# A change to a kernel

A Trainium2 kernel in Tile. Each change is traced through the code before it is run; then its result is given, and at the end why.

## The inputs

From the reference program:

~~~python
kernel_name = 'mk_prb_d1_jaxref_r8_c9dc63'
_drawn_inputs = setup_inputs
def setup_inputs(seed: int=0):
    np.random.seed(seed)
    _w = jnp.asarray
    def _L0_attn_setup():
        import jax, jax.numpy as jnp
        import numpy as np
        HEADS = 16
        SCALE = 8.0
        EPS = 1e-12
        def _l2norm(t):
            n = jnp.sqrt(jnp.sum(t * t, axis=-1, keepdims=True))
            return t / jnp.maximum(n, EPS)
        key = jax.random.key(seed)
        k0, k1, k2, k3, k4 = jax.random.split(key, 5)
        b, n, d = (1, 512, 128)
        w_scale = 1.0 / np.sqrt(d)
        return {'x': jax.random.normal(k0, (b, n, d), dtype=jnp.float32), 'Wq': jax.random.normal(k1, (d, d), dtype=jnp.float32) * w_scale, 'Wk': jax.random.normal(k2, (d, d), dtype=jnp.float32) * w_scale, 'Wv': jax.random.normal(k3, (d, d), dtype=jnp.float32) * w_scale, 'Wo': jax.random.normal(k4, (d, d), dtype=jnp.float32) * w_scale}
    _L0_attn_in = _L0_attn_setup()
    def _L0_ffn_setup():
        import jax, jax.numpy as jnp
        import numpy as np
        B, S, H, M, E, K = (4, 256, 128, 512, 8, 2)
        key = jax.random.key(seed)
        ks = jax.random.split(key, 6)
        x = jax.random.normal(ks[0], (B, S, H), dtype=jnp.float32)
        Wr = jax.random.normal(ks[1], (E, H), dtype=jnp.float32) * (1.0 / np.sqrt(H))
        W1 = jax.random.normal(ks[2], (E, M, H), dtype=jnp.float32) * np.sqrt(2.0 / (H + M))
        b1 = jax.random.normal(ks[3], (E, M), dtype=jnp.float32) * 1e-06
        W2 = jax.random.normal(ks[4], (E, H, M), dtype=jnp.float32) * np.sqrt(2.0 / (H + M))
        b2 = jax.random.normal(ks[5], (E, H), dtype=jnp.float32) * 1e-06
        return {'x': x, 'Wr': Wr, 'W1': W1, 'b1': b1, 'W2': W2, 'b2': b2}
    _L0_ffn_in = _L0_ffn_setup()
    _d = {'L0_attn_x': _L0_attn_in['x'], 'L0_attn_Wq': _L0_attn_in['Wq'], 'L0_attn_Wk': _L0_attn_in['Wk'], 'L0_attn_Wv': _L0_attn_in['Wv'], 'L0_attn_Wo': _L0_attn_in['Wo'], 'L0_ffn_Wr': _L0_ffn_in['Wr'], 'L0_ffn_W1': _L0_ffn_in['W1'], 'L0_ffn_b1': _L0_ffn_in['b1'], 'L0_ffn_W2': _L0_ffn_in['W2'], 'L0_ffn_b2': _L0_ffn_in['b2']}
    _x0 = _d['L0_attn_x']
    _d['L0_attn_x'] = jax.random.normal(jax.random.fold_in(jax.random.key(seed), 1), (16, 512, 128), dtype=_x0.dtype)
    del _x0
    return _d
def setup_inputs(seed=0):
    import zlib
    import numpy as np
    out = dict(_drawn_inputs(seed))
    spreads = {}
    factors = {}
    for name, (base, spread) in spreads.items():
        noise = np.random.default_rng([zlib.crc32(name.encode()), seed]).standard_normal(out[name].shape)
        drawn = base * np.exp(spread * noise) if base else spread * noise
        out[name] = jnp.asarray(drawn.astype(out[name].dtype))
    for name, factor in factors.items():
        out[name] = (out[name] * factor).astype(out[name].dtype)
    return out
~~~

## The kernel

This version passes the check below.

~~~python
from contextlib import ExitStack
from types import SimpleNamespace
import concourse.bass as bass
import concourse.tile as tile
from concourse import mybir
from concourse.bass import ts
from concourse.masks import make_identity
from concourse._compat import with_exitstack
F32 = mybir.dt.float32
I32 = mybir.dt.int32
AF = mybir.ActivationFunctionType
ALU = mybir.AluOpType
AX = mybir.AxisListType
PSUM = bass.MemoryType.PSUM
HEADS = 16
SCALE = 8.0
L2_EPS = 1e-12
LN_EPS = 1e-5
@with_exitstack
def attention_moe_kernel(
    ctx: ExitStack,
    tc: tile.TileContext,
    x: bass.AP,
    wq: bass.AP,
    wk: bass.AP,
    wv: bass.AP,
    wo: bass.AP,
    wrT: bass.AP,
    w1T: bass.AP,
    b1T: bass.AP,
    w2T: bass.AP,
    b2: bass.AP,
    out: bass.AP,
):
    nc = tc.nc
    B, S, D = x.shape
    E = wrT.shape[1]
    M = w1T.shape[2]
    P = 128
    NC = S // P
    NM = M // P
    DH = D // HEADS
    VW = 12
    TB = 32
    NQKV = 3 * D
    NG = 4
    GB = 4
    LAG = 2
    PAIR = 5
    PER = NG // 2 * PAIR
    T = B * S
    NT = B * NC
    BT = 2 * P
    NB = 2 * T // BT + E - 1
    NR = 3
    NFILL = -(-NB * BT // (P * NR))
    SLOTS = NFILL * P * NR
    ROW = D + 4
    FIRST = B - 2
    AHEAD = (FIRST - 1) // 2
    const = ctx.enter_context(tc.tile_pool(name="const", bufs=1))
    keep = ctx.enter_context(tc.tile_pool(name="keep", bufs=1))
    x_sb = []
    def load_x(b):
        t = keep.tile([P, NC, D], F32, tag=f"x{b}", name=f"x{b}")
        nc.sync.dma_start(t, x[b].rearrange("(c p) d -> p c d", p=P))
        x_sb.append(t)
    wall = const.tile([P, NQKV], F32, name="wall")
    wr_sb = const.tile([P, 32], F32, name="wr_sb")
    wo_sb = const.tile([P, D], F32, name="wo_sb")
    b1_sb = const.tile([P, E, NM], F32, name="b1_sb")
    nc.vector.memset(wr_sb, 0.0)
    nc.scalar.dma_start(wr_sb[:, :E], wrT)
    for n, w in enumerate((wq, wk, wv)):
        nc.scalar.dma_start(wall[:, n * D : (n + 1) * D], w)
    nc.scalar.dma_start(wo_sb, wo)
    nc.scalar.dma_start(b1_sb, b1T)
    for b in range(B):
        load_x(b)
    dram = ctx.enter_context(
        tc.tile_pool(name="dram", bufs=1, space=bass.MemoryType.DRAM)
    )
    slots = dram.tile([SLOTS, ROW], F32, name="slots")
    results = dram.tile([2 * T, D], F32, name="results")
    ident = const.tile([P, P], F32, name="ident")
    make_identity(nc, ident)
    hm4 = const.tile([P, NG, P // (NG * DH)], F32, name="hm4")
    nc.gpsimd.memset(hm4, 1.0)
    for sign, base in ((1, 0), (-1, DH - 1)):
        nc.gpsimd.affine_select(
            out=hm4,
            in_=hm4,
            compare_op=ALU.is_ge,
            fill=0.0,
            base=base,
            pattern=[[-sign * DH, NG], [-sign * NG * DH, P // (NG * DH)]],
            channel_multiplier=sign,
        )
    hmask = const.tile([P, NG], F32, name="hmask")
    nc.vector.tensor_reduce(hmask, hm4, AX.X, ALU.add)
    causal = const.tile([P, P], F32, name="causal")
    nc.gpsimd.memset(causal, 1.0)
    nc.gpsimd.affine_select(
        out=causal, in_=causal, compare_op=ALU.is_ge, fill=0.0, base=0,
        pattern=[[1, P]], channel_multiplier=-1,
    )
    tri = const.tile([P, E, E], F32, name="tri")
    nc.gpsimd.memset(tri, 1.0)
    nc.gpsimd.affine_select(
        out=tri,
        in_=tri,
        compare_op=ALU.is_gt,
        fill=0.0,
        base=0,
        pattern=[[1, E], [-1, E]],
        channel_multiplier=0,
    )
    xnT2 = [
        keep.tile([P, 2, S], F32, tag=f"xnT{b}", name=f"xnT{b}") for b in range(0, B, 2)
    ]
    xnT = [xnT2[b // 2][:, b % 2] for b in range(B)]
    pos = keep.tile([P, 2, NT], I32, name="pos")
    bexp = keep.tile([P, NB], F32, name="bexp")
    bexp_i = keep.tile([P, NB], I32, name="bexp_i")
    bias1 = keep.tile([P, NB, NM], F32, name="bias1")
    pool = lambda name, bufs, **kw: ctx.enter_context(
        tc.tile_pool(name=name, bufs=bufs, **kw)
    )
    p1 = pool("p1", 1)
    p2 = pool("p2", 2)
    sm = pool("sm", 2)
    exp_p = pool("exp_p", 4)
    ps_sim = pool("ps_sim", 3, space=PSUM)
    ps_av = pool("ps_av", 1, space=PSUM)
    ps_m = pool("ps_m", 1, space=PSUM)
    av = ps_av.tile([P, S], F32, name="av")
    nc.vector.memset(av, 0.0)
    def misc(name):
        return ps_m.tile([P, 512], F32, tag="misc", name=name)
    def SIM(name):
        return ps_sim.tile([P, 2, S], F32, tag="sim", name=name)[:, 0]
    vaugs = [
        p1.tile([P, NC, HEADS, VW], F32, tag=f"vaug{n}", name=f"vaug{n}") for n in range(2)
    ]
    rctx = ExitStack()
    rs = rctx.enter_context(tc.tile_pool(name="rs", bufs=1))
    rows_all = rs.tile([P, NT, ROW], F32, name="rows")
    rows = [rows_all[:, b * NC : (b + 1) * NC] for b in range(B)]
    lg = rs.tile([P, NT, E], F32, name="lg")
    wsel = rs.tile([P, 2, NT], F32, name="wsel")
    sels = [rs.tile([P, NT, E], F32, tag=f"sel{k}", name=f"sel{k}") for k in range(2)]
    st = rs.tile([P, NT, 6], F32, name="st")
    rstd = rs.tile([P, NT], F32, name="rstd")
    shift = rs.tile([P, NT], F32, name="shift")
    ones = rs.tile([P, P], F32, name="ones")
    upper = rs.tile([P, P], F32, name="upper")
    iota_b = rs.tile([P, NB], F32, name="iota_b")
    steps_bt = rs.tile([P, T // BT], F32, name="steps_bt")
    back_e = rs.tile([P, E], F32, name="back_e")
    def scratch(name, n):
        return rs.tile([P, NB * E], F32, tag="scratch", name=name, bufs=2)[:, :n]
    def stats(b):
        for c in range(NC):
            nc.vector.bn_stats(st[:, b * NC + c], x_sb[b][:, c])
    def newton(y, var, t, steps=3):
        for _ in range(steps):
            nc.vector.tensor_mul(t, y, y)
            nc.vector.tensor_mul(t, t, var)
            nc.vector.scalar_tensor_tensor(y, t, 1.5, y, ALU.add, ALU.mult)
    def guess(y, var):
        nc.vector.tensor_scalar(
            y.bitcast(I32), var.bitcast(I32), -0.5, float(0x5F3759DF), ALU.mult, ALU.add
        )
        nc.vector.tensor_single_scalar(var, var, -0.5, ALU.mult)
    def scales(b0, b1, root):
        cols = slice(b0 * NC, b1 * NC)
        n = (b1 - b0) * NC
        have = {}
        even, odd = st[:, cols, 1], st[:, cols, 4]
        def variance():
            dif = have["dif"] = sm.tile([P, n], F32, tag="dif", name=f"dif{b0}")
            var = have["var"] = sm.tile([P, n], F32, tag="var", name=f"var{b0}")
            nc.vector.tensor_sub(dif, even, odd)
            nc.vector.tensor_mul(var, dif, dif)
            nc.vector.scalar_tensor_tensor(
                var, var, D / 4.0, st[:, cols, 2], ALU.mult, ALU.add
            )
            nc.vector.tensor_add(var, var, st[:, cols, 5])
            nc.vector.tensor_scalar(var, var, 1.0 / D, LN_EPS, ALU.mult, ALU.add)
            if root:
                nc.scalar.activation(var, var, AF.Sqrt)
        def first():
            guess(rstd[:, cols], have["var"])
            newton(rstd[:, cols], have["var"], have["dif"], 1)
        def second():
            newton(rstd[:, cols], have["var"], have["dif"], 2)
        def shifts():
            if root:
                nc.vector.reciprocal(rstd[:, cols], have["var"])
            dif = have["dif"]
            nc.vector.tensor_add(dif, even, odd)
            nc.vector.scalar_tensor_tensor(
                shift[:, cols], dif, -0.5, rstd[:, cols], ALU.mult, ALU.mult
            )
        return [variance, shifts] if root else [variance, first, second, shifts]
    def normalise(b, engines):
        for c, engine in enumerate(engines):
            i = b * NC + c
            to, what = rows[b][:, c, :D], x_sb[b][:, c]
            by, less = rstd[:, i : i + 1], shift[:, i : i + 1]
            if engine is nc.scalar:
                nc.scalar.activation(to, what, AF.Identity, bias=less, scale=by)
            elif engine is nc.vector:
                nc.vector.tensor_scalar(to, what, by, less, ALU.mult, ALU.add)
            else:
                on_pool(nc.gpsimd.tensor_scalar, to, what, by, less, ALU.mult, ALU.add)
    def turn_x(b, bank, copy):
        for c in range(NC):
            nc.tensor.transpose(bank[:, ts(c, P)], rows[b][:, c, :D], ident)
        copy(xnT[b], bank)
    turned = {}
    def logits(b0):
        lt = misc(f"lt{b0}")
        for g in range(GB):
            nc.tensor.matmul(
                lt[32 * g : 32 * g + 32], wr_sb, xnT[b0 + g], start=True, stop=True
            )
        ltT = turned[b0] = scratch(f"ltT{b0}", S)
        nc.vector.tensor_copy(ltT, lt)
    def turn_logits(b0):
        ltT = turned.pop(b0)
        pt = misc(f"lg{b0}")
        for c in range(NC):
            nc.tensor.transpose(pt[:, ts(c, P)], ltT[:, ts(c, P)], ident)
        nc.vector.tensor_copy(
            lg[:, b0 * NC : (b0 + GB) * NC].rearrange("p (g c) e -> p c g e", g=GB),
            pt.rearrange("p (c g w) -> p c g w", g=GB, w=32)[:, :, :, :E],
        )
    def route():
        three = [P, NT, E]
        wide = lambda t: t.unsqueeze(2).to_broadcast(three)
        tops = [rs.tile([P, NT], F32, name=f"mx{k}") for k in range(2)]
        at = rs.tile([P, NT], F32, name="at")
        have = {}
        def per_expert(name):
            return scratch(name, NT * E).rearrange("p (n e) -> p n e", e=E)
        def best(k):
            seen = have["rest"] if k else lg
            nc.vector.tensor_reduce(tops[k], seen, AX.X, ALU.max)
            val = have["val"] = per_expert(f"val{k}")
            nc.vector.tensor_tensor(val, seen, wide(tops[k]), ALU.is_equal)
        def pick(k):
            val = have["val"]
            nc.vector.tensor_mul(val, val, back_e.unsqueeze(1).to_broadcast(three))
            nc.vector.tensor_reduce(at, val, AX.X, ALU.max)
        def mark(k):
            nc.vector.tensor_tensor(sels[k], have["val"], wide(at), ALU.is_equal)
            if not k:
                nc.vector.tensor_scalar(
                    rows_all[:, :, D + 1], at, -1.0, float(E), ALU.mult, ALU.add
                )
                rest = have["rest"] = per_expert("rest")
                nc.vector.scalar_tensor_tensor(
                    rest, sels[0], -3.0e38, lg, ALU.mult, ALU.add
                )
        def weights():
            pr = have["pr"] = per_expert("pr")
            nc.vector.tensor_sub(pr, lg, wide(tops[0]))
            for k in range(2):
                nc.vector.tensor_sub(wsel[:, k], tops[k], tops[0])
        def exps():
            nc.scalar.activation(have["pr"], have["pr"], AF.Exp)
            nc.scalar.activation(wsel, wsel, AF.Exp)
        def shares():
            sums = have["sums"] = rs.tile([P, NT], F32, name="sums")
            each = sums.unsqueeze(1).to_broadcast([P, 2, NT])
            nc.vector.tensor_reduce(sums, have["pr"], AX.X, ALU.add)
            nc.vector.reciprocal(sums, sums)
            nc.vector.tensor_mul(wsel, wsel, each)
        def gates():
            sums = have["sums"]
            nc.vector.tensor_add(sums, wsel[:, 0], wsel[:, 1])
            nc.vector.reciprocal(sums, sums)
            nc.vector.tensor_mul(rows_all[:, :, D + 2], wsel[:, 0], sums)
            nc.vector.tensor_sub(wsel[:, 1], wsel[:, 1], wsel[:, 0])
            nc.vector.tensor_mul(rows_all[:, :, D + 3], wsel[:, 1], sums)
        picks = [lambda f=f, k=k: f(k) for k in range(2) for f in (best, pick, mark)]
        return picks + [weights, exps, shares, gates]
    def place():
        have = {}
        def per_expert(name, n=NT):
            return scratch(name, n * E).rearrange("p (n e) -> p n e", e=E)
        def new(name, shape):
            return rs.tile(shape, F32, tag=name, name=name)
        def taken():
            both = have["both"] = per_expert("both")
            nc.vector.tensor_add(both, sels[0], sels[1])
        def count():
            counted = misc("counted")
            cnt = have["cnt"] = new("cnt", [NT, E])
            for e in range(E):
                nc.tensor.matmul(
                    counted[:NT, e : e + 1], have["both"][:, :, e], ones[:, 0:1],
                    start=True, stop=True,
                )
            nc.vector.tensor_copy(cnt, counted[:NT, :E])
        def total():
            total = misc("total")
            nc.tensor.matmul(total[:, :E], ones[:NT], have["cnt"], start=True, stop=True)
            tot = have["tot"] = new("tot", [P, E])
            nc.vector.tensor_copy(tot, total[:, :E])
        def starts():
            many = T // BT
            more = scratch("more", E * many).rearrange("p (e n) -> p e n", n=many)
            nblk, start, end = (new(n, [P, E]) for n in ("nblk", "start", "end"))
            nc.vector.tensor_tensor(
                more,
                have["tot"].unsqueeze(2).to_broadcast([P, E, many]),
                steps_bt.unsqueeze(1).to_broadcast([P, E, many]),
                ALU.is_gt,
            )
            nc.vector.tensor_reduce(nblk, more, AX.X, ALU.add)
            sq = new("sq", [P, E, E])
            nc.vector.tensor_mul(sq, tri, nblk.unsqueeze(1).to_broadcast([P, E, E]))
            nc.vector.tensor_reduce(start, sq, AX.X, ALU.add)
            nc.vector.tensor_add(end, start, nblk)
            nc.vector.tensor_single_scalar(start, start, float(BT), ALU.mult)
            have.update(start=start, end=end)
        def earlier():
            have["early"] = per_expert("early")[:NT]
            nc.vector.tensor_mul(
                have["early"],
                have["cnt"].unsqueeze(1).to_broadcast([NT, NT, E]),
                upper[:NT, :NT].unsqueeze(2).to_broadcast([NT, NT, E]),
            )
        def slot():
            ahead = misc("ahead").rearrange("p (n e) -> p n e", e=E)
            nc.tensor.matmul(ahead, upper, have["both"], start=True, stop=False)
            nc.tensor.matmul(ahead, ones[:NT], have["early"], start=False, stop=True)
            have["slot"] = per_expert("slot")
            nc.vector.tensor_add(
                have["slot"], ahead,
                have["start"].unsqueeze(1).to_broadcast([P, NT, E]),
            )
        def choose(k):
            mine = per_expert(f"mine{k}")
            at = new("slot_k", [P, NT])
            nc.vector.tensor_mul(mine, have["slot"], sels[k])
            nc.vector.tensor_reduce(at, mine, AX.X, ALU.add)
            nc.vector.tensor_copy(pos[:, k], at)
            if k:
                sends.extend(
                    lambda k=k, i=i: send(k, i) for i in range(NT) for k in range(2)
                )
        def ended():
            past = have["past"] = per_expert("past", NB)
            nc.vector.tensor_tensor(
                past,
                iota_b.unsqueeze(2).to_broadcast([P, NB, E]),
                have["end"].unsqueeze(1).to_broadcast([P, NB, E]),
                ALU.is_ge,
            )
        def owners():
            nc.vector.tensor_reduce(bexp, have["past"], AX.X, ALU.add)
            nc.vector.tensor_scalar_min(bexp, bexp, float(E - 1))
            nc.vector.tensor_copy(bexp_i, bexp)
        def own():
            have["own"] = per_expert("own", NB)
            nc.vector.tensor_tensor(
                have["own"],
                bexp.unsqueeze(2).to_broadcast([P, NB, E]),
                iota_b[:, :E].unsqueeze(1).to_broadcast([P, NB, E]),
                ALU.is_equal,
            )
        def bias(m):
            have["part"] = per_expert(f"part_m{m}", NB)
            nc.vector.tensor_mul(
                have["part"], have["own"],
                b1_sb[:, :, m].unsqueeze(1).to_broadcast([P, NB, E]),
            )
        def biased(m):
            nc.vector.tensor_reduce(bias1[:, :, m], have["part"], AX.X, ALU.add)
        return [
            taken, count, total, starts, earlier, slot, lambda: choose(0), lambda: choose(1)
        ], [ended, owners, own] + [
            lambda f=f, m=m: f(m) for m in range(NM) for f in (bias, biased)
        ]
    sends = []
    issued = [None, []]
    def on_pool(op, *args, sent=False, **kw):
        with ExitStack() as order:
            if issued[0] is not None:
                order.enter_context(tc.issue_after(issued[0].ins))
            if not sent:
                for dma in issued[1]:
                    order.enter_context(tc.issue_after(dma.ins))
            ins = op(*args, **kw)
        if sent:
            issued[1].append(ins)
        else:
            issued[:] = [ins, []]
        return ins
    def send(k, i):
        dma = on_pool(
            nc.gpsimd.indirect_dma_start,
            slots[:, :],
            bass.IndirectOffsetOnAxis(ap=pos[:, k, i : i + 1], axis=0),
            rows[i // NC][:, i % NC],
            None,
            sent=True,
        )
        apart(dma, "sent")
    def apart(ins, group):
        tc.declare_no_dep(ins.ins, group=group, reason="rows of their own")
        tc.add_to_no_dep_group(group, ins.ins)
    W1, W2, W3 = P, 2 * P, 3 * P
    stages, sums_of = [], []
    for r in range(0, NG, 2):
        stages += [
            ((r, 0, 0),), ((r, 1, 0), (r, 3, W3)), ((r, 2, 0), (r + 1, 2, W2)),
            ((r + 1, 0, 0),), ((r + 1, 1, 0), (r + 1, 3, W3)),
        ]
        n = len(stages) - PAIR
        sums_of += [
            ((n, 0),), ((n + 1, 0), (n + 1, 1)), ((n + 2, 0),),
            ((n + 3, 0), (n + 2, 1)), ((n + 4, 0), (n + 4, 1)),
        ]
    live, plan = {}, {}
    ON_DVE = (1, 4, 6, 9)
    def at_stage(t, step):
        plan.setdefault(t, []).append(step)
    def prep(b):
        t0 = PER * b
        s = live[b] = {}
        s["vaug"] = vaugs[b % 2]
        def proj(c, bank=misc):
            if not c:
                s["qkv"] = p2.tile([P, NC, NQKV], F32, tag="qkv", name=f"qkv{b}")
            pp = bank(f"proj{b}_{c}")
            nc.tensor.matmul(
                pp[:, :NQKV], xnT[b][:, ts(c, P)], wall, start=True, stop=True
            )
            nc.scalar.copy(s["qkv"][:, c], pp[:, :NQKV])
        heads = lambda t: t.rearrange("p c (h d) -> p c h d", d=DH)
        def squares(c):
            if not c:
                s["qkn"] = p1.tile([P, NC, 2 * D], F32, tag="qkn", name=f"qkn{b}")
            qk = s["qkv"][:, c, : 2 * D]
            on_pool(nc.gpsimd.tensor_mul, s["qkn"][:, c], qk, qk)
        def values(c):
            on_pool(
                nc.gpsimd.tensor_copy,
                s["vaug"][:, c : c + 2, :, 0:DH],
                heads(s["qkv"][:, c : c + 2, 2 * D : 3 * D]),
            )
        n = NC * 2 * HEADS
        def sums():
            s["ss"] = sm.tile([P, n], F32, tag="ss", name=f"ss{b}", bufs=1)
            nc.vector.tensor_reduce(
                s["ss"].rearrange("p (c h) -> p c h", c=NC), heads(s["qkn"]), AX.X, ALU.add
            )
        def root_now(meanwhile):
            s["rn"] = sm.tile([P, n], F32, tag="rn", name=f"rn{b}", bufs=1)
            nc.vector.tensor_scalar_max(s["ss"], s["ss"], L2_EPS * L2_EPS)
            nc.scalar.activation(s["ss"], s["ss"], AF.Sqrt)
            meanwhile()
            nc.vector.reciprocal(s["rn"], s["ss"])
        def root_start():
            s["rn"] = sm.tile([P, n], F32, tag="rn", name=f"rn{b}", bufs=1)
            nc.vector.tensor_scalar_max(s["ss"], s["ss"], L2_EPS * L2_EPS)
            guess(s["rn"], s["ss"])
        def root_step():
            t = sm.tile([P, n], F32, tag="t", name=f"t{b}")
            newton(s["rn"], s["ss"], t, 1)
        def scale():
            nc.vector.tensor_mul(
                heads(s["qkn"]),
                heads(s["qkv"][:, :, : 2 * D]),
                s["rn"].rearrange("p (c h) -> p c h", c=NC).unsqueeze(3).to_broadcast(
                    [P, NC, 2 * HEADS, DH]
                ),
            )
        def turn_q():
            pt = misc(f"qt{b}")
            for c in range(NC):
                nc.tensor.transpose(pt[:, ts(c, P)], s["qkn"][:, c, :D], ident)
            s["qT"] = p2.tile([P, S], F32, tag="qT", name=f"qT{b}")
            nc.vector.tensor_copy(s["qT"], pt)
        def turn_k(bank=misc):
            pt = bank(f"kt{b}")
            for c in range(NC):
                nc.tensor.transpose(pt[:, ts(c, P)], s["qkn"][:, c, D:], ident)
            s["kr"] = p1.tile([P, S], F32, tag="turned", name=f"kr{b}")
            nc.vector.tensor_copy(s["kr"], pt)
        def alone(r):
            if not r:
                s["kT"] = p2.tile([P, NG, S], F32, tag="kT", name=f"kT{b}")
            nc.vector.tensor_scalar_mul(s["kT"][:, r], s["kr"], hmask[:, r : r + 1])
        if not b:
            return SimpleNamespace(
                proj=proj, squares=squares, values=values, sums=sums, root_now=root_now,
                scale=scale, turn_q=turn_q, turn_k=turn_k, alone=alone,
            )
        times = (-18, -17, -14, -11) if b > 1 else (-11, -11, -10, -9)
        for c, t in enumerate(times):
            at_stage(t0 + t, lambda c=c: proj(c, SIM if t0 + t < 0 and c else misc))
        for t, step in (
            (-11, lambda: squares(0)), (-11, lambda: squares(1)),
            (-10 + (b == 1), lambda: squares(2)), (-9 + (b == 1), lambda: squares(3)),
            (-8, lambda: values(0)),
            (-7, lambda: values(2)), (-7, sums), (-7, root_start), (-7, root_step),
            (-6, root_step), (-5, root_step), (-4, scale), (-3, turn_q), (-2, turn_k),
            (-2, lambda: alone(0)), (-1, lambda: alone(1)), (0, lambda: alone(2)),
            (b != B - 1, lambda: alone(3)),
        ):
            at_stage(t0 + t, step)
    def scores(b, n):
        s = live[b]
        halves = [
            ps_sim.tile([P, 2, S], F32, tag="sim", name=f"sim{b}_{n}_{h}")
            for h in range(2)
        ]
        for r, j, col in stages[n]:
            for g in range(NG):
                group = slice(32 * g, 32 * g + 32)
                nc.tensor.matmul(
                    halves[g // 2][:, g % 2, col : col + (NC - j) * P],
                    s["kT"][group, r, ts(j, P)],
                    s["qT"][group, j * P :],
                    start=True,
                    stop=True,
                )
        ex = s[n] = exp_p.tile([P, NG, S], F32, tag="ex", name=f"ex{b}_{n}")
        for h, half in enumerate(halves):
            nc.scalar.activation(ex[:, 2 * h : 2 * h + 2], half, AF.Exp, scale=SCALE)
        cols = [col for _, _, col in stages[n]]
        step = (cols[-1] - cols[0] or S) // P
        diag = ex.rearrange("p g (j q) -> p g j q", q=P)[:, :, ::step]
        masks.append((diag, n in ON_DVE and not router and b < FIRST, step == 3))
    def mask(diag, on_dve, apart):
        many = diag.shape[2]
        if on_dve:
            nc.vector.tensor_mul(
                diag, diag,
                causal.unsqueeze(1).unsqueeze(1).to_broadcast([P, NG, many, P]),
            )
            return
        apart = apart or many == 1
        for part in [diag[:, :, i] for i in range(many)] if apart else [diag]:
            on_pool(
                nc.gpsimd.affine_select,
                out=part, in_=part, compare_op=ALU.is_ge, fill=0.0, base=0,
                pattern=[[0, NG], [1, P]] if apart else [[0, NG], [0, 2], [1, P]],
                channel_multiplier=-1,
            )
    def weigh(b, n):
        s = live[b]
        last = n % PAIR in (2, 4)
        for i, (m, part) in enumerate(sums_of[n]):
            r, j, col = stages[m][part]
            for g in range(NG):
                nc.tensor.matmul(
                    av[32 * g : 32 * g + VW, j * P :],
                    s["vaug"][:, j, NG * g + r],
                    s[m][:, g, col : col + (NC - j) * P],
                    start=(j == 0),
                    stop=last and i == len(sums_of[n]) - 1,
                )
        if last:
            if not r:
                s["mid"] = p1.tile([P, NG, S], F32, tag="mid", name=f"mid{b}")
            nc.vector.transpose(s["mid"][:, r], av)
    NB32 = S // TB
    def finish(b):
        t0 = PER * b + PER + LAG
        s = live[b]
        cols = lambda t: t.rearrange("p r (c v) -> p r c v", v=TB)
        def product(r0, r1):
            if not r0:
                s["den"] = sm.tile([P, NG, NB32], F32, tag="den", name=f"den{b}", bufs=1)
                s["o"] = p1.tile([P, NB32, NG, DH], F32, tag="o", name=f"o{b}")
            den, mid = s["den"][:, r0:r1], cols(s["mid"])[:, r0:r1]
            nc.vector.reciprocal(den, mid[:, :, :, DH])
            nc.vector.tensor_mul(
                s["o"][:, :, r0:r1],
                mid[:, :, :, :DH].rearrange("p r c d -> p c r d"),
                den.rearrange("p r c -> p c r").unsqueeze(3).to_broadcast(
                    [P, NB32, r1 - r0, DH]
                ),
            )
        def turn():
            s["oT"] = p1.tile([P, S], F32, tag="turned", name=f"oT{b}")
            nc.vector.transpose(s["oT"], s["o"].rearrange("p c r d -> p (c r d)"))
        def wout():
            po = misc(f"po{b}")
            for c in range(NC):
                nc.tensor.matmul(
                    po[:, ts(c, P)], s["oT"][:, ts(c, P)], wo_sb, start=True, stop=True
                )
            xb = x_sb[b].rearrange("p c d -> p (c d)")
            nc.vector.tensor_add(xb, po, xb)
            store(b)
            if b == B - 1:
                stored.pop(b)()
            del live[b]
        if b == B - 1:
            at_stage(t0 - PAIR, lambda: product(0, 2))
            at_stage(t0 - 1, lambda: product(2, NG))
        else:
            at_stage(t0 - 1, lambda: product(0, NG))
        for n, step in ((0, turn), (2, wout)):
            at_stage(t0 + n, step)
        if b >= FIRST:
            late.append((0, b))
    ep, late = {}, []
    def fetch(i):
        e = nc.sync.value_load(bexp_i[0:1, i : i + 1], min_val=0, max_val=E - 1)
        xg = ep["w_p"].tile([P, 2, ROW], F32, tag="xg", name=f"xg{i}")
        both = xnT2[i % AHEAD]
        w1, w2 = both[:, 0], both[:, 1].rearrange("p (m d) -> p m d", d=D)
        bb = ep["w_p"].tile([P, D], F32, tag="bb", name=f"bb{i}")
        nc.sync.dma_start(
            xg, slots[i * BT : (i + 1) * BT].rearrange("(c p) w -> p c w", p=P)
        )
        nc.sync.dma_start(w1, w1T[:, bass.ds(e, 1)].rearrange("p a m -> p (a m)"))
        nc.sync.dma_start(
            both[:, 1], w2T[:, bass.ds(e, 1)].rearrange("p a m d -> p (a m d)")
        )
        nc.sync.dma_start(bb, b2[bass.ds(e, 1)].to_broadcast([P, D]))
        return dict(xg=xg, w1=w1, w2=w2, bb=bb)
    def turn_rows(i, s):
        pt = misc(f"xgt{i}")
        for c in range(2):
            nc.tensor.transpose(pt[:, ts(c, P)], s["xg"][:, c, :D], ident)
        s["xgT"] = ep["g_p"].tile([P, BT], F32, tag="xgT", name=f"xgT{i}")
        nc.vector.tensor_copy(s["xgT"], pt[:, :BT])
        s["to"] = ep["y_p"].tile([P, 2], I32, tag="to", name=f"to{i}")
        nc.vector.scalar_tensor_tensor(
            s["to"], s["xg"][:, :, D + 1], bexp[:, i : i + 1], s["xg"][:, :, D],
            ALU.not_equal, ALU.add,
        )
        s["gate"] = ep["y_p"].tile([P, 2], F32, tag="gate", name=f"gate{i}")
        nc.vector.scalar_tensor_tensor(
            s["gate"], s["xg"][:, :, D + 1], bexp[:, i : i + 1], s["xg"][:, :, D + 3],
            ALU.not_equal, ALU.mult,
        )
        nc.vector.tensor_add(s["gate"], s["gate"], s["xg"][:, :, D + 2])
    def hidden(i, s):
        half = ps_sim.tile([P, 2, S], F32, tag="sim", name=f"ph{i}")
        ph = half.rearrange("p a (b s) -> p (a b) s", s=BT)
        for m in range(NM):
            nc.tensor.matmul(ph[:, m], s["w1"][:, ts(m, P)], s["xgT"], start=True, stop=True)
        s["gT"] = ep["g_p"].tile([P, NM, BT], F32, tag="gT", name=f"gT{i}")
        for m in range(NM):
            nc.scalar.activation(
                s["gT"][:, m], ph[:, m], AF.Gelu, bias=bias1[:, i, m : m + 1]
            )
    def mix(i, s):
        py = av.rearrange("p (c d) -> p c d", d=D)
        for c in range(2):
            for m in range(NM):
                nc.tensor.matmul(
                    py[:, c], s["gT"][:, m, ts(c, P)], s["w2"][:, m],
                    start=(m == 0), stop=(m == NM - 1),
                )
        y = ep["y_p"].tile([P, 2, D], F32, tag="y", name=f"y{i}")
        nc.vector.tensor_add(
            y, py[:, :2], s["bb"].unsqueeze(1).to_broadcast([P, 2, D])
        )
        nc.vector.tensor_mul(y, y, s["gate"].unsqueeze(2).to_broadcast([P, 2, D]))
        for c in range(2):
            apart(
                on_pool(
                    nc.gpsimd.indirect_dma_start,
                    results[:, :],
                    bass.IndirectOffsetOnAxis(ap=s["to"][:, c : c + 1], axis=0),
                    y[:, c],
                    None,
                    bounds_check=2 * T - 1,
                    oob_is_err=False,
                    sent=True,
                ),
                "results",
            )
    got = []
    def first_blocks():
        for name, bufs in (("w_p", AHEAD), ("g_p", 2), ("y_p", 6)):
            ep[name] = ctx.enter_context(tc.tile_pool(name=name, bufs=bufs))
        for i in range(AHEAD - 1):
            got.append(fetch(i))
        turn_rows(0, got[0])
    def experts():
        for i in range(NB):
            hidden(i, got[i])
            if i == NB - 1:
                scores(FIRST, 0)
                pending.append((FIRST, 0))
            else:
                turn_rows(i + 1, got[i + 1])
            if i < LAG:
                weigh(*pending.pop(0))
            else:
                mix(i - 1, got[i - 1])
            if i == LAG - 1:
                for n in range(LAG - 1):
                    mix(n, got[n])
            if i % 5 == 4 and i // 5 <= PER:
                for step in plan.pop(PER * FIRST + i // 5, []):
                    step()
            n = i + AHEAD - 1
            if n < NB:
                got.append(fetch(n))
        mix(NB - 1, got[NB - 1])
        late[:0] = [(PER * FIRST + 6, n) for n in range(FIRST)]
        bring(0)
        bring(1)
    brought = {}
    def bring(b):
        yt = ep["g_p"].tile([P, NC, 2, D], F32, tag="yt", name=f"yt{b}", bufs=3)
        nc.sync.dma_start(
            yt,
            results[2 * S * b : 2 * S * (b + 1)].rearrange(
                "(c p k) d -> p c k d", p=P, k=2
            ),
        )
        brought[b] = yt
    ready, stored = set(), {}
    def combine(b):
        if b + 2 < B:
            bring(b + 2)
        yt = brought.pop(b)
        for k in range(2):
            nc.vector.tensor_add(x_sb[b], x_sb[b], yt[:, :, k])
        store(b)
        for n in list(stored)[: 0 if b < PAIR else 1 if b + 2 < B else 4]:
            stored.pop(n)()
    def store(b):
        if b in ready:
            stored[b] = lambda: nc.sync.dma_start(
                out[b].rearrange("(c p) d -> p c d", p=P), x_sb[b]
            )
        ready.add(b)
    ctx.enter_context(
        tc.manual_schedule(
            engines={
                mybir.EngineType.PE, mybir.EngineType.SP,
                mybir.EngineType.DVE, mybir.EngineType.Activation,
            }
        )
    )
    nc.gpsimd.memset(ones, 1.0)
    nc.gpsimd.affine_select(
        out=upper, in_=ones, compare_op=ALU.is_gt, fill=0.0, base=0,
        pattern=[[1, P]], channel_multiplier=-1,
    )
    count_up = scratch("count_up", NT + NB + T // BT + E).bitcast(I32)
    first = 0
    for to, base, step, per_partition in (
        (rows_all[:, :, D], 0, 2 * P, 2), (iota_b, 0, 1, 0), (steps_bt, 0, BT, 0),
        (back_e, E, -1, 0),
    ):
        n = to.shape[1]
        count = count_up[:, first : first + n]
        nc.gpsimd.iota(
            count, pattern=[[step, n]], base=base, channel_multiplier=per_partition
        )
        nc.vector.tensor_copy(to, count)
        first += n
    spare = lg.rearrange("p n e -> p (n e)")
    nc.vector.memset(spare, 0.0)
    def keep_busy(n):
        for _ in range(n):
            nc.tensor.matmul(misc("idle"), spare[:, :P], spare, start=True, stop=True)
    keep_busy(4)
    stats(0)
    for step in scales(0, 1, True):
        step()
    fill = scratch("fill", NR * ROW).rearrange("p (r w) -> p r w", w=ROW)
    nc.gpsimd.memset(fill, 0.0)
    nc.gpsimd.memset(fill[:, :, D : D + 1], float(2 * T))
    for k in range(NFILL):
        nc.sync.dma_start(
            slots[k * P * NR : (k + 1) * P * NR].rearrange("(p r) w -> p r w", r=NR),
            fill,
        )
    for t in vaugs:
        nc.gpsimd.memset(t, 0.0)
        nc.gpsimd.memset(t[:, :, :, DH : DH + 1], 1.0)
    ACT, POOL, DVE = nc.scalar, nc.gpsimd, nc.vector
    zero = prep(0)
    normalise(0, (ACT, ACT, DVE, DVE))
    turn_x(0, SIM("xnt0"), nc.scalar.copy)
    for b in range(1, 4):
        stats(b)
    variance, shifts = scales(1, 4, True)
    for c in range(NC):
        zero.proj(c, SIM if c else misc)
        zero.squares(c)
        if c == 1:
            variance()
            stats(4)
            shifts()
    keep_busy(2)
    normalise(1, (ACT,) * NC)
    stats(5)
    stats(6)
    zero.values(0)
    zero.values(2)
    normalise(3, (POOL,) * NC)
    zero.sums()
    zero.root_now(lambda: stats(7))
    turn_x(1, SIM("xnt1"), nc.scalar.copy)
    keep_busy(2)
    normalise(2, (ACT,) * NC)
    turn_x(2, SIM("xnt2"), nc.scalar.copy)
    zero.scale()
    variance, shifts = scales(4, 8, True)
    variance()
    nc.scalar.activation(hm4[:, 0, 0:1], hm4[:, 0, 0:1], AF.Exp)
    keep_busy(1)
    zero.turn_q()
    zero.turn_k(SIM)
    zero.alone(0)
    zero.alone(1)
    shifts()
    normalise(4, (POOL,) * NC)
    for t in range(3):
        at_stage(t, lambda t=t: normalise(5 + t, (ACT, POOL, POOL, POOL)))
    at_stage(0, lambda: zero.alone(2))
    at_stage(1, lambda: zero.alone(3))
    def turn(b):
        turn_x(b, misc(f"xnt{b}"), nc.vector.tensor_copy)
    side = [
        lambda step=step, b=b: step(b)
        for step, b in (
            (turn, 3), (turn, 4), (turn, 5), (turn, 6), (turn, 7), (logits, 0),
            (turn_logits, 0), (logits, 4), (turn_logits, 4), (turn, 8), (turn, 9),
            (turn, 10), (turn, 11), (logits, 8), (turn_logits, 8), (turn, 12), (turn, 13),
            (turn, 14), (turn, 15), (logits, 12), (turn_logits, 12),
        )
    ]
    variance, first, second, shifts = scales(8, B, False)
    feed = [
        [lambda b=b: stats(b) for b in range(8, 11)],
        [lambda b=b: stats(b) for b in range(11, 14)],
        [lambda b=b: stats(b) for b in range(14, B)] + [variance], [], [first],
        [second, shifts],
    ] + [[lambda b=b: normalise(b, (ACT, POOL, POOL, POOL))] for b in range(8, B)]
    for t, steps in enumerate(feed):
        for step in steps:
            at_stage(t, step)
    (places, later) = place()
    routing = route() + places
    router = []
    for t, steps in (
        (20, (0,)), (22, (1,)), (25, (2,)), (26, (3,)), (27, (4, 5)), (28, (6,)),
        (29, (7, 10)), (30, (8, 11)), (32, (9, 12)), (35, (13,)), (36, (14,)), (37, (15,)),
        (38, (16,)), (39, (17,)),
    ):
        router += [(t, routing[n]) for n in steps]
    assert len(router) == len(routing)
    pending, masks = [], []
    def stage(t, b, n):
        due_masks = masks[:]
        del masks[:]
        if b is not None:
            for _ in range(2 if t % PER in (1, 5, 8) else 1):
                if sends:
                    sends.pop(0)()
            if (b, n) != (FIRST, 0):
                scores(b, n)
                pending.append((b, n))
        if side:
            side.pop(0)()
        for args in due_masks:
            mask(*args)
        if b is None or len(pending) > LAG:
            weigh(*pending.pop(0))
        due(t)
    def due(t):
        for step in plan.pop(t, []):
            step()
        while router and router[0][0] <= t:
            assert not side
            router.pop(0)[1]()
        if later and not router and t % PER in (2, 7, 8, 9):
            later.pop(0)()
        for _ in range(2 if t % PAIR == 3 else t % PER != 1):
            if late and late[0][0] <= t:
                combine(late.pop(0)[1])
    prep(1)
    for step in plan.pop(-1):
        step()
    for b in range(B):
        if b + 2 < B:
            prep(b + 2)
        finish(b)
        if b == FIRST:
            while sends:
                sends.pop(0)()
            rctx.close()
            for args in masks:
                mask(*args)
            del masks[:]
            first_blocks()
            experts()
        for n in range(PER):
            stage(PER * b + n, b, n)
    t = PER * B
    while pending:
        stage(t, None, None)
        t += 1
    while plan or late:
        due(t)
        t += 1
def kernel(**inputs):
    import numpy as np
    import concourse.bacc as bacc
    from concourse.bass_utils import run_bass_kernel_spmd
    P = 128
    w1 = np.asarray(inputs["L0_ffn_W1"])
    w2 = np.asarray(inputs["L0_ffn_W2"])
    b1 = np.asarray(inputs["L0_ffn_b1"])
    E, M, D = w1.shape
    laid_out = {
        "x": inputs["L0_attn_x"],
        "wq": inputs["L0_attn_Wq"],
        "wk": inputs["L0_attn_Wk"],
        "wv": inputs["L0_attn_Wv"],
        "wo": inputs["L0_attn_Wo"],
        "wrT": np.asarray(inputs["L0_ffn_Wr"]).T,
        "w1T": w1.transpose(2, 0, 1),
        "b1T": b1.reshape(E, M // P, P).transpose(2, 0, 1),
        "w2T": w2.reshape(E, D, M // P, P).transpose(3, 0, 2, 1),
        "b2": inputs["L0_ffn_b2"],
    }
    nc = bacc.Bacc("TRN2", target_bir_lowering=False, num_devices=1)
    arrays, args = {}, []
    for name, a in laid_out.items():
        a = np.ascontiguousarray(a)
        arrays[f"in_{name}_dram"] = a
        args.append(
            nc.dram_tensor(
                f"in_{name}_dram", a.shape, mybir.dt.from_np(a.dtype), kind="ExternalInput"
            ).ap()
        )
    shape = np.asarray(inputs["L0_attn_x"]).shape
    args.append(nc.dram_tensor("out_0_dram", shape, F32, kind="ExternalOutput").ap())
    with tile.TileContext(nc) as tc:
        attention_moe_kernel(tc, *args)
    r = run_bass_kernel_spmd(nc, [arrays], core_ids=[0])
    return r.results[0]["out_0_dram"]
~~~

## The check

Each version is built for the chip and then run in the instruction-level simulator with its race detector on. The run must end, and the outputs must be finite and agree with the reference within bounds. A version can fail by a data race, a semaphore race, a deadlock, NaN or inf, wrong values, a read of memory that it has not written, or a refusal by the build. The simulator fills memory that was never written with NaN and refuses most reads of bytes that still belong to an earlier tile. Tile gives a tile its slot at its first write; tiles of one tag take their slots in the order in which the code first writes them, while other ready work may be reordered; a deadlock over slots is found when the kernel is built.

## Change 1, to the kernel above

~~~diff
--- before.py
+++ after.py
@@ -162,7 +162,7 @@
     def stats(b):
         for c in range(NC):
             nc.vector.bn_stats(st[:, b * NC + c], x_sb[b][:, c])
-    def newton(y, var, t, steps=3):
+    def newton(y, var, t, steps):
         for _ in range(steps):
             nc.vector.tensor_mul(t, y, y)
             nc.vector.tensor_mul(t, t, var)
@@ -171,7 +171,12 @@
         nc.vector.tensor_scalar(
             y.bitcast(I32), var.bitcast(I32), -0.5, float(0x5F3759DF), ALU.mult, ALU.add
         )
+    def by_log(y, var):
+        nc.scalar.activation(y, var, AF.Ln)
+        nc.scalar.activation(y, y, AF.Exp, scale=-0.5)
+    def refine(y, var, t, steps):
         nc.vector.tensor_single_scalar(var, var, -0.5, ALU.mult)
+        newton(y, var, t, steps)
     def scales(b0, b1, root):
         cols = slice(b0 * NC, b1 * NC)
         n = (b1 - b0) * NC
@@ -189,20 +194,19 @@
             nc.vector.tensor_scalar(var, var, 1.0 / D, LN_EPS, ALU.mult, ALU.add)
             if root:
                 nc.scalar.activation(var, var, AF.Sqrt)
-        def first():
-            guess(rstd[:, cols], have["var"])
-            newton(rstd[:, cols], have["var"], have["dif"], 1)
-        def second():
-            newton(rstd[:, cols], have["var"], have["dif"], 2)
+            else:
+                by_log(rstd[:, cols], var)
         def shifts():
+            dif = have["dif"]
             if root:
                 nc.vector.reciprocal(rstd[:, cols], have["var"])
-            dif = have["dif"]
+            else:
+                refine(rstd[:, cols], have["var"], dif, 1)
             nc.vector.tensor_add(dif, even, odd)
             nc.vector.scalar_tensor_tensor(
                 shift[:, cols], dif, -0.5, rstd[:, cols], ALU.mult, ALU.mult
             )
-        return [variance, shifts] if root else [variance, first, second, shifts]
+        return variance, shifts
     def normalise(b, engines):
         for c, engine in enumerate(engines):
             i = b * NC + c
@@ -459,19 +463,18 @@
             nc.vector.tensor_reduce(
                 s["ss"].rearrange("p (c h) -> p c h", c=NC), heads(s["qkn"]), AX.X, ALU.add
             )
+            nc.vector.tensor_scalar_max(s["ss"], s["ss"], L2_EPS * L2_EPS)
         def root_now(meanwhile):
             s["rn"] = sm.tile([P, n], F32, tag="rn", name=f"rn{b}", bufs=1)
-            nc.vector.tensor_scalar_max(s["ss"], s["ss"], L2_EPS * L2_EPS)
             nc.scalar.activation(s["ss"], s["ss"], AF.Sqrt)
             meanwhile()
             nc.vector.reciprocal(s["rn"], s["ss"])
-        def root_start():
+        def root():
             s["rn"] = sm.tile([P, n], F32, tag="rn", name=f"rn{b}", bufs=1)
-            nc.vector.tensor_scalar_max(s["ss"], s["ss"], L2_EPS * L2_EPS)
-            guess(s["rn"], s["ss"])
+            (by_log if b < B - 1 else guess)(s["rn"], s["ss"])
         def root_step():
             t = sm.tile([P, n], F32, tag="t", name=f"t{b}")
-            newton(s["rn"], s["ss"], t, 1)
+            refine(s["rn"], s["ss"], t, 1 if b < B - 1 else 3)
         def scale():
             nc.vector.tensor_mul(
                 heads(s["qkn"]),
@@ -508,8 +511,8 @@
             (-11, lambda: squares(0)), (-11, lambda: squares(1)),
             (-10 + (b == 1), lambda: squares(2)), (-9 + (b == 1), lambda: squares(3)),
             (-8, lambda: values(0)),
-            (-7, lambda: values(2)), (-7, sums), (-7, root_start), (-7, root_step),
-            (-6, root_step), (-5, root_step), (-4, scale), (-3, turn_q), (-2, turn_k),
+            (-7, lambda: values(2)), (-7, sums), (-6, root),
+            (-5, root_step), (-4, scale), (-3, turn_q), (-2, turn_k),
             (-2, lambda: alone(0)), (-1, lambda: alone(1)), (0, lambda: alone(2)),
             (b != B - 1, lambda: alone(3)),
         ):
@@ -816,7 +819,9 @@
     zero.scale()
     variance, shifts = scales(4, 8, True)
     variance()
-    nc.scalar.activation(hm4[:, 0, 0:1], hm4[:, 0, 0:1], AF.Exp)
+    nc.scalar.add_instruction(
+        mybir.InstLoadActFuncSet(name=nc.get_next_instruction_name(), act_func_set_id=6)
+    )
     keep_busy(1)
     zero.turn_q()
     zero.turn_k(SIM)
@@ -839,12 +844,12 @@
             (turn, 14), (turn, 15), (logits, 12), (turn_logits, 12),
         )
     ]
-    variance, first, second, shifts = scales(8, B, False)
+    variance, shifts = scales(8, B, False)
     feed = [
         [lambda b=b: stats(b) for b in range(8, 11)],
         [lambda b=b: stats(b) for b in range(11, 14)],
-        [lambda b=b: stats(b) for b in range(14, B)] + [variance], [], [first],
-        [second, shifts],
+        [lambda b=b: stats(b) for b in range(14, B)] + [variance], [], [],
+        [shifts],
     ] + [[lambda b=b: normalise(b, (ACT, POOL, POOL, POOL))] for b in range(8, B)]
     for t, steps in enumerate(feed):
         for step in steps:
@@ -853,9 +858,9 @@
     routing = route() + places
     router = []
     for t, steps in (
-        (20, (0,)), (22, (1,)), (25, (2,)), (26, (3,)), (27, (4, 5)), (28, (6,)),
-        (29, (7, 10)), (30, (8, 11)), (32, (9, 12)), (35, (13,)), (36, (14,)), (37, (15,)),
-        (38, (16,)), (39, (17,)),
+        (20, (0,)), (22, (1,)), (23, (2,)), (24, (3,)), (27, (4,)), (28, (5, 10)),
+        (30, (6, 11)), (31, (12, 7)), (32, (8,)), (33, (13,)), (34, (14,)), (35, (15,)),
+        (36, (16,)), (37, (9,)), (38, (17,)),
     ):
         router += [(t, routing[n]) for n in steps]
     assert len(router) == len(routing)
@@ -883,7 +888,7 @@
         while router and router[0][0] <= t:
             assert not side
             router.pop(0)[1]()
-        if later and not router and t % PER in (2, 7, 8, 9):
+        if later and not router and t % PER in (3, 4, 8, 9):
             later.pop(0)()
         for _ in range(2 if t % PAIR == 3 else t % PER != 1):
             if late and late[0][0] <= t:
~~~

### Trace

1. The diff, hunk by hunk.
   - `newton` loses its default step count.
   - `guess` loses the `-0.5` scaling of `var`. `by_log` (Ln, then Exp with scale -0.5) is new. `refine` scales `var`, then calls `newton`.
   - `scales` replaces `first`/`second` with `by_log` in `variance` and one refinement in `shifts`; it touches `rstd`, `var`, `dif`.
   - `prep` moves the clamp into `sums`; `root_start` becomes `root`; one `root_step` does all the refinement; tags `ss`, `rn`, `t`.
   - The step table has sums at -7, root at -6, root_step at -5.
   - The dummy Exp on `hm4` becomes a bare `InstLoadActFuncSet` with id 6.
   - `feed` drops `first` and `second`.
   - `router` gets new times and a new order over the `scratch` tag.
   - `later` fires at t % 10 in (3, 4, 8, 9).

2. Calls of the altered helpers. `newton` is now called only from `refine`, with a count. `guess` is called only from `root`. No call relies on the removed default, and the names `first` and `second` vanish together with their uses. A later `first = 0` is a plain integer. This closes.

3. Is `var` scaled exactly once before Newton, and not before Ln? `by_log` reads the unscaled `var` and writes y = Ln(var), then y = Exp(-0.5·y) = var^-0.5. `refine` then does `nc.vector.tensor_single_scalar(var, var, -0.5, ALU.mult)`, and `newton` computes t = y²·(-0.5 var) and y = (t + 1.5)·y. That is the right iteration. For b = 15, `guess` reads the raw bits of unscaled `ss`, and `refine` scales once and makes 3 steps, the same arithmetic as the old three `root_step` calls. Each `ss` from batch 1 on meets `refine` once, since the plan lists `root_step` once for each of those batches.

4. Can Ln see zero or a negative? `var` ends with `1.0 / D, LN_EPS`, so it is at least 1e-5. `ss` is clamped to 1e-24 at the end of `sums`, one stage before `root`; that is a normal fp32. The `root_now` path of batch 0 calls `zero.sums()` first, so its Sqrt also sees the clamp. Finite throughout.

5. Precision. The Trainium skill's ScalarE page puts measured exp at up to 165 ULP. One Newton step squares the relative error, so 2e-5 becomes about 1e-9, below fp32 rounding. An error of 1e-5 in Ln would likewise disappear. The single refinement suffices.

6. Order in `scales(8, B, False)`. `feed` still has six entries before the normalise lists: t=2 variance, t=3 and 4 empty, t=5 shifts, t=6 normalise(8). `rstd` columns 32..63 are written by ACT at t=2 and refined by DVE at t=5, `shift` follows, then normalise reads both. `turn(8)` is side index 9, at t=9. The in-place DVE write of `var` after ACT's Ln read is a tracked dependency between tile accesses. `dif` and `var` have two buffers each, and the pair of `scales(4, 8)` was consumed before stage 0.

7. Slots with one buffer. For batch b, `ss` is written at 10b-7 and last used at 10b-5; the next is written at 10b+3. `rn` is written at 10b-6 and last read in `scale` at 10b-4; the next comes at 10b+4. For b=1: sums at t=3, rn at t=4, refinement at 5, scale at 6; batch 0's `rn` was finished in `zero.scale()`. No slot waits on a later reader.

8. Does Ln land among Gelu work? FIRST=14 and the expert section runs plan times 140 to 150. Batch 15 has root at 144, hence `b < B - 1` false and `guess` on DVE. Batch 14 has root at 134, before the experts. Ln and Exp share a set by the ScalarE page, so while that set is loaded the two need no switch between them.

9. Router order. The list is 0 best0, 1 pick0, 2 mark0, 3 best1, 4 pick1, 5 mark1, 6 weights, 7 exps, 8 shares, 9 gates, 10 taken, 11 count, 12 total, 13 starts, 14 earlier, 15 slot, 16 choose0, 17 choose1. The new sequence is 0,1,2,3,4,5,10,6,11,12,7,8,13,14,15,16,9,17: 18 entries, each once, so the assert holds. Side has 21 entries popped at t=0..20 before `due`, so `assert not side` at t=20 holds.

10. Could two `scratch` slots be too few? Walk: val0 (t20); rest joins (t23), val0 dies; val1 (t24), rest dies after best1; val1 lives to mark1 (t28); `both` is taken at t28 beside it. pr at t30 takes the slot of val1, dead. count reads both. exps (t31) and shares (t32) finish pr. more at t33 takes pr's slot and dies there. early at t34 takes it. The slot matmuls at t35 end both and early before `slot` is first written. mine0 at t36 and mine1 at t38 use the other slot. gates at t37 allocates none. Never more than two live. `ltT` ended at t20 before `best(0)`. No deadlock.

11. Data of the moved steps. taken needs sels[0] and sels[1], the latter from mark1, run just before it. gates needs `sums` and `wsel`, rs tiles that nothing from t32 to t37 overwrites. The sends read the gate columns of `rows_all`, and `sends.extend` runs only in choose(1) at t38, after gates at t37; the first send pops at t39. Their reads follow all row writes.

12. `later` has 11 steps: t=38 ended, 39 owners, 43 own, 44 bias0, 48, 49, 53, 54, 58, 59, 63. At t=38 the router empties before the test. past/own/part keep at most two slots. `bexp_i` and `bias1` are ready long before t=140.

13. The bare load: could removing the write to `hm4` starve a reader? `hmask` was reduced from `hm4` earlier and nothing reads it later. The new instruction has no tile operand, so it adds no memory hazard; it sits in ACT program order under the manual schedule. Id 6 is below the total of named sets in any plausible table, but the name behind it is not printed. The Trainium skill says the back end places a load before every activation that needs one, so a mismatched preload alone would not make Ln or Exp wrong. How the builder accepts this hand-made instruction is not shown.

14. Weighing. No arithmetic, slot or ordering fault was found. The riskiest new access is the `both` tile kept across weights, exps and shares, closed by pr dying in shares at t32 before `more` is first written at t33. The remaining doubt is the builder's handling of the explicit table load. The forecast is a pass.

Verdict before the run: it passes the check (chance of passing: 85 in 100).

### Result

The version passed the check. It also gave the right result on a Trainium2 chip.

## Why change 1 passed

A near version deadlocked:

~~~text
DeadlockException: Deadlock detected!
Tile more_1516 (needed by I-1520, InstTensorTensor from kernel.py::320) is waiting for a slot of tag 'scratch' of pool 'rs' (bufs=2); all of that tag's slots are held by both_1391, pr_1440.
If the tiles on a line above must be live at the same time, raise bufs= for their tag or give some of them another tag.
  line 954, in kernel: with tile.TileContext(nc) as tc:
~~~

From that version to this one:

~~~diff
--- before.py
+++ after.py
@@ -860,5 +860,5 @@
     for t, steps in (
         (20, (0,)), (22, (1,)), (23, (2,)), (24, (3,)), (27, (4,)), (28, (5, 10)),
-        (30, (6, 11)), (31, (12, 7)), (32, (13,)), (33, (14,)), (34, (8,)), (35, (15,)),
+        (30, (6, 11)), (31, (12, 7)), (32, (8,)), (33, (13,)), (34, (14,)), (35, (15,)),
         (36, (16,)), (37, (9,)), (38, (17,)),
     ):
~~~

The riskiest place is the new router order over the tag of `scratch`, which has `bufs=2`. DVE is in the `manual_schedule` set, so its work follows the order of the code.

- `both` is written at t=28 and read by `count` and then by `slot` at t=35.
- `pr` is written at t=30 and read last by `shares` (routing step 8), in `nc.vector.tensor_reduce(sums, have["pr"], AX.X, ALU.add)`.
- `starts` (step 13) first writes `more`, which needs one of those two slots.

The passing version has `(32, (8,)), (33, (13,))`: `pr` is finished one stage before `more` asks for its slot. `early` at t=34 reuses that slot after `more`. `slot` is written only after the matmuls that read `both` and `early`.

The near version has `(32, (13,))` and `(34, (8,))`. Its message names `more_1516` waiting while `both_1391, pr_1440` hold all slots. `pr` could be released only by `shares`, which stood behind `more` in DVE order; `both` waited for its last reader, the first matmul of `slot` at t=35, which stands later in the code behind TensorE work that itself waits for DVE work queued after `more`. The build found the cycle, so no program resulted.

The rule on shared slots comes from the code's `bufs=2` and the message.

The trace in hindsight. Step 10 decided it: it follows both live tiles and has `pr` dying in `shares` at t=32 before `more` at t=33, the exact pair that the near message names. Step 5's figure for the Ln error and step 13's remark on id 6, "any plausible table", rest on guesses. The result settles that the builder accepts the hand-made table load and that one refinement meets the check's bounds; the chip's right result supports both there. Which functions set 6 holds stays unprinted.

To carry over. When steps on a manually ordered engine are rescheduled over a shared two-slot tag, list for each first write the tiles of that tag still awaiting a reader, and check that at most one remains, so that a slot is free.
